# A change to a kernel

A Trainium2 kernel in raw Bass. Each change is traced through the code before it is run; then its result is given, and at the end why.

## The inputs

From the reference program:

~~~python
kernel_name = 'mk_seq_postln_d1_jaxref_r8_3904c6'
_drawn_inputs = setup_inputs
def setup_inputs(seed: int=0):
    np.random.seed(seed)
    _w = jnp.asarray
    def _L0_attn_setup():
        import jax, jax.numpy as jnp
        import numpy as np
        D_MODEL, N_HEADS, BATCH, SEQ = (128, 16, 2, 256)
        def get_freqs(seq, n_dim):
            inv_freq = 1.0 / 10000.0 ** (jnp.arange(0, n_dim, 2, dtype=jnp.float32) / n_dim)
            pos = jnp.arange(seq, dtype=jnp.float32)
            return pos[:, None] * inv_freq[None, :]
        def rope(x, freq):
            cos = jnp.cos(freq)[None, :, None, :]
            sin = jnp.sin(freq)[None, :, None, :]
            x1, x2 = (x[..., ::2], x[..., 1::2])
            r1 = x1 * cos - x2 * sin
            r2 = x1 * sin + x2 * cos
            return jnp.stack([r1, r2], axis=-1).reshape(x.shape)
        key = jax.random.key(seed)
        ks = jax.random.split(key, 5)
        w_scale = 0.01
        return {'x': jax.random.normal(ks[0], (BATCH, SEQ, D_MODEL), dtype=jnp.float32), 'qw': jax.random.normal(ks[1], (D_MODEL, D_MODEL), dtype=jnp.float32) * w_scale, 'kw': jax.random.normal(ks[2], (D_MODEL, D_MODEL), dtype=jnp.float32) * w_scale, 'vw': jax.random.normal(ks[3], (D_MODEL, D_MODEL), dtype=jnp.float32) * w_scale, 'ow': jax.random.normal(ks[4], (D_MODEL, D_MODEL), dtype=jnp.float32) * w_scale}
    _L0_attn_in = _L0_attn_setup()
    def _L0_ffn_setup():
        import jax, jax.numpy as jnp
        import numpy as np
        B, S, D, F, E, K = (4, 256, 128, 512, 4, 2)
        key = jax.random.key(seed)
        k = jax.random.split(key, 6)
        x = jax.random.normal(k[0], (B, S, D), jnp.float32)
        router_w = jax.random.normal(k[1], (D, E), jnp.float32) * D ** (-0.5)
        router_b = jnp.zeros((E,), jnp.float32)
        w1 = jax.random.normal(k[2], (E, D, F), jnp.float32) * 0.02
        w3 = jax.random.normal(k[3], (E, D, F), jnp.float32) * 0.02
        w2 = jax.random.normal(k[4], (E, F, D), jnp.float32) * 0.02
        return {'x': x, 'router_w': router_w, 'router_b': router_b, 'w1': w1, 'w3': w3, 'w2': w2}
    _L0_ffn_in = _L0_ffn_setup()
    _d = {'L0_attn_x': _L0_attn_in['x'], 'L0_attn_qw': _L0_attn_in['qw'], 'L0_attn_kw': _L0_attn_in['kw'], 'L0_attn_vw': _L0_attn_in['vw'], 'L0_attn_ow': _L0_attn_in['ow'], 'L0_ffn_router_w': _L0_ffn_in['router_w'], 'L0_ffn_router_b': _L0_ffn_in['router_b'], 'L0_ffn_w1': _L0_ffn_in['w1'], 'L0_ffn_w3': _L0_ffn_in['w3'], 'L0_ffn_w2': _L0_ffn_in['w2']}
    _x0 = _d['L0_attn_x']
    _d['L0_attn_x'] = jax.random.normal(jax.random.fold_in(jax.random.key(seed), 1), (2, 1024, 128), dtype=_x0.dtype)
    del _x0
    return _d
def setup_inputs(seed=0):
    import zlib
    import numpy as np
    out = dict(_drawn_inputs(seed))
    spreads = {'L0_ffn_router_b': (0.0, 0.8)}
    factors = {'L0_attn_qw': 8.0,
     'L0_attn_kw': 8.0,
     'L0_attn_vw': 8.0,
     'L0_attn_ow': 8.0,
     'L0_ffn_router_w': 8.0,
     'L0_ffn_w1': 6.408,
     'L0_ffn_w3': 6.392,
     'L0_ffn_w2': 6.372}
    for name, (base, spread) in spreads.items():
        noise = np.random.default_rng([zlib.crc32(name.encode()), seed]).standard_normal(out[name].shape)
        drawn = base * np.exp(spread * noise) if base else spread * noise
        out[name] = jnp.asarray(drawn.astype(out[name].dtype))
    for name, factor in factors.items():
        out[name] = (out[name] * factor).astype(out[name].dtype)
    return out
~~~

## The kernel

This version passes the check below. Parts that the changes do not touch are left out, as marked.

~~~python
from contextlib import ExitStack
import numpy as np
import concourse.bass as bass
from concourse import mybir
F32 = mybir.dt.float32
F32R = mybir.dt.float32r
BF16 = mybir.dt.bfloat16
ALU = mybir.AluOpType
ACT = mybir.ActivationFunctionType
AX = mybir.AxisListType
P = 128
B, S, D = 2, 1024, 128
H = 16
DH = D // H
E, F = 4, 512
T = B * S
EPS = 1e-5
GH = 4
QD = P // GH
NG = H // GH
GROUPS = B * NG
CH = 512
NC = S // CH
CHUNKS = T // CH
TI = CH // P
# ... lines 26 to 38 left out
FT = F // P
UNITS = E * FT
# ... lines 41 to 48 left out
T_TILES = [(c, kt) for c in range(NC) for kt in range(TI * (c + 1))]
# ... lines 50 to 56 left out
SB = 3
TB = 2
HB = 4
PB = 4
C_STEPS = 15
# ... lines 62 to 73 left out
E_LAST = 3
# ... lines 75 to 134 left out
def steady_plan(order, done=0):
# ... lines 136 to 138 left out
    tiles, use, plan = iter(T_TILES[done + 1 if done else 0:]), iter(range(len(order))), []
# ... lines 140 to 154 left out
PROLOGUE = stage_plan(True, False)
STEADY = steady_plan(STEADY_ORDER)
assert [sum(x[0] == k for x in STEADY) for k in ("S", "T", "PV", "MROWS", "NORM")] == [NS, NT, NPV, 2, 2]
FIRST = steady_plan(FIRST_ORDER, done=TI - 1)
LAST = stage_plan(False, True)
SMALL = sum(x[0] in ("MROWS", "NORM") for x in STEADY)
STAGES = [PROLOGUE, FIRST] + [STEADY] * (GROUPS - 2) + [LAST]
JOBS = [(s, step) for s, plan in enumerate(STAGES) for step in plan if step[0] in ("S", "MROWS", "NORM")]
JOB = {x: i for i, x in enumerate(JOBS)}
NJOBS = len(JOBS)
# ... lines 165 to 167 left out
def last_norm(s, c):
    at = [JOB[x] for x in JOBS if x[1][:2] == ("NORM", c) and x[0] <= s
          and (x[0] < s or ("OCOPY", c, 0) in STAGES[s] and STAGES[s].index(x[1]) < STAGES[s].index(("OCOPY", c, 0)))]
    return at[-1] + 1 if at else 0
PIECE = 3 * E * F // (GROUPS - 2)
# ... lines 173 to 184 stand in the diff
    ctx = ExitStack()
    with ctx:
        def sb(name, shape, dt=F32):
            return ctx.enter_context(nc.sbuf_tensor(name, shape, dt))
        def sem(name):
            return ctx.enter_context(nc.semaphore(name))
# ... lines 191 to 195 left out
        bank = [*low, *(t[:, i, :] for t in t_bank for i in range(2)), o_bank, small_bank]
        job_bank = [low[0], low[1], small_bank]
        def halves(ch, e):
            parts = 2 if (ch, e) == (CHUNKS - 1, E - 1) else 1
            return [slice(k * CH // parts, (k + 1) * CH // parts) for k in range(parts)]
        def ring(s, step):
            return small_bank if s == GROUPS else job_bank[JOB[s, step] % SB]
# ... lines 203 to 208 stand in the diff
        tri = sb("tri", [P, 2, E * E])
        wqk = sb("wqk", [P, 4, D])
        wv, wo = sb("wv", [P, D]), sb("wo", [P, D])
        rw, rb = sb("rw", [P, E]), sb("rb", [P, E])
        xT = sb("xT", [P, T])
        x_res = sb("x_res", [P, T // P, D])
# ... lines 215 to 224 left out
        num = sb("num", [P, PB, GH, CH])
# ... lines 226 to 239 left out
        max_part = [sb(f"max_part{c}", [P, PARTS, NPR, NB], BF16) for c in range(NC)]
        max_rows = [sb(f"max_rows{c}", [NPR * PARTS * NB, P], BF16) for c in range(NC)]
        o_sb = [sb(f"o_sb{c}", [P, CH]) for c in range(NC)]
        rden = sb("rden", [P, NC, TI, GH])
        merged = sb("merged", [P, GROUPS + 1, S // P, QD])
        v_tok = sb("v_tok", [P, T // P, D])
# ... lines 246 to 264 stand in the diff
        ld_w = sem("ld_w")
        zeros_stored = sem("zeros_stored")
        ops_filled = sem("ops_filled")
        q_loaded = [[sem(f"q_loaded{u}{c}") for c in range(NC)] for u in range(2)]
        k_loaded = [[sem(f"k_loaded{u}{c}") for c in range(NC)] for u in range(2)]
        v_laid = [sem(f"v_laid{u}") for u in range(2)]
        rot_ready, proj_ready, turned, roped_ready, rest_ready = (sem(n) for n in (
            "rot_ready", "proj_ready", "turned", "roped_ready", "rest_ready"))
        part_ready = [sem(f"part_ready{r}") for r in range(PARTS)]
        last_z = sem("last_z")
        late_turned, late_step, late_ready = sem("late_turned"), sem("late_step"), sem("late_ready")
        parts_stored = [[sem(f"parts_stored{i}{x}") for x in "qk"] for i in range(CHUNKS)]
        v_proj, v_cleared, v_copied = (sem(n) for n in ("v_proj", "v_cleared", "v_copied"))
        job_ready, job_read = sem("job_ready"), sem("job_read")
        t_ready, t_exped = sem("t_ready"), sem("t_exped")
        masked, pv_done, o_copied = sem("masked"), sem("pv_done"), sem("o_copied")
        max_split, max_joined, split_step, ident_cast = sem("max_split"), sem("max_joined"), sem("split_step"), sem("ident_cast")
# ... lines 282 to 290 stand in the diff
        f_w2 = sem("f_w2")
        c_step, f_step = sem("c_step"), sem("f_step")
        f_var, f_rstd, f_z = sem("f_var"), sem("f_rstd"), sem("f_z")
        out_stored = sem("out_stored")
        def load_table(eng, c):
            cols = slice(c * CH, (c + 1) * CH)
            eng.dma_start(cos_sb[:, cols], cos_t[:, cols]).then_inc(ld_tab[c], 16)
            eng.dma_start(sin_sb[:, cols], sin_t[:, cols]).then_inc(ld_tab[c], 16)
# ... lines 299 to 308 left out
        def load_k(eng, n, u, c):
            cols = slice(c * CH, (c + 1) * CH)
# ... lines 311 to 315 left out
        def _(sp):
# ... lines 317 to 367 left out
            def stage(plan, s, u, load=False):
                n = s - 1
                v = 1 - u
                for step in plan:
                    if step[0] == "MROWS":
                        send_rows(s, step, u if step[1] == 0 else v)
                    if not load:
                        continue
                    if step == ("T", 1, 0, 0, 0):
                        sp.wait_ge(t_ready, NT * n + SEG_T[0])
                        if s + 1 == NG:
                            for ch in range(NC, CHUNKS):
                                for stored in parts_stored[ch]:
                                    sp.wait_ge(stored, PARTS * 16)
                        load_q(sp, s + 1, v, 0)
                        if s == 2:
                            for block_n in range(PROJ_FIRST, 2 * CHUNKS):
                                store(block_n)
                    if step == ("T", 1, TI, 0, 0):
                        sp.wait_ge(t_ready, NT * n + T_END[2 * TI - 1])
                        load_k(sp, s + 1, v, 0)
                        sp.wait_ge(w_split, 1 + n)
                        sp.dma_start(w_raw[:, :], w_all[:, bass.ds(n * PIECE, PIECE)]).then_inc(ld_w, 16)
                    if step == ("END",):
# ... lines 392 to 404 stand in the diff
            for credit in (w_split,):
                pool.sem_inc(credit, 1)
            pool.memset(q_flat[0][:, :].bitcast(F32), 0.0).then_inc(ops_filled, 1)
            pool.memset(k_op[0][:, :, :], 1.0).then_inc(ops_filled, 1)
# ... lines 409 to 412 left out
            def late_block(k):
                n, r = PROJ_FIRST + k // LATE_STEPS, k % LATE_STEPS
                at = n - PROJ_FIRST
                cols = slice(n // 2 % NC * CH, (n // 2 % NC + 1) * CH)
# ... lines 417 to 452 left out
            def split_max(s, c):
                first = 5 * (NC * s + c)
# ... lines 455 to 469 left out
            def stage(plan, n, u, split=False):
                done = 0
                for step in plan:
                    if step[0] == "S":
                        done += 1
                        if done in (SEG_S[0], NS):
                            split_max(n + 1, done // NS)
                        if (n + 1, done) in LATE_AT:
                            late_block(LATE_AT.index((n + 1, done)))
                    if 0 <= n < GROUPS - 1 and step == ("T", 1, 1, 0, 0):
                        pool.wait_ge(pv_done, PB + NPV * n)
                        lay_v((n + 1) % NG, (n + 1) // NG, u)
                    if step[0] == "C":
                        between(0, step[1], first=True)
                    if step[0] == "E":
                        experts(0, step[1])
                    if step[0] != "T":
                        continue
                    _, c, kt, h, ahead = step
                    if kt >= TI * c and h + 1 == GH // t_heads(c, kt):
                        t = T_TILES.index((c, kt))
                        off = t_off(c, kt)
                        pool.wait_ge(t_exped, TB + NT * (n + ahead) + T_END[t])
                        tile = num[:, t % PB, :, off:off + P]
                        pool.affine_select(out=tile, in_=tile, compare_op=ALU.is_ge, fill=0.0, base=0,
                                           pattern=[[0, GH], [1, P]], channel_multiplier=-1)\
                            .then_inc(masked, 1)
                    if split and step == ("T", 1, 0, 1, 0):
                        pool.wait_ge(w_hi_done, n)
                        pool.tensor_tensor(w_lo[:, bass.ds((n - 1) * PIECE, PIECE)], w_raw[:, :],
                                           w_hi[:, bass.ds((n - 1) * PIECE, PIECE)].bitcast(F32), ALU.subtract)\
                            .then_inc(w_split, 1)
# ... lines 502 to 506 left out
            pool.wait_ge(v_cleared, 4)
            pool.wait_ge(v_copied, NC)
            lay_v(0, 0, 0)
            stage(PROLOGUE, -1, 0)
# ... lines 511 to 520 stand in the diff
            def experts(ch, n):
                if 1 <= n <= UNITS and not (ch == CHUNKS - 1 and n == UNITS):
                    m = n - 1
                    pool.wait_ge(f_hi, ch * UNITS + m + 1)
                    pool.wait_ge(f_w2, ch * UNITS + m + 1)
                    pool.tensor_tensor(hid_lo[:, m % HB, :], hid[:, m % HB, :], hid_hi[:, m % HB, :].bitcast(F32),
# ... lines 527 to 550 stand in the diff
        def _(act):
# ... lines 552 to 558 stand in the diff
                pair = wqk[:, i, :].rearrange("p (n two) -> p n two", two=2)
                turn = wqk[:, i + 1, :].rearrange("p (n two) -> p n two", two=2)
                act.activation(turn[:, :, 0], pair[:, :, 1], ACT.Copy, scale=-1.0)
                act.activation(turn[:, :, 1], pair[:, :, 0], ACT.Copy).then_inc(rot_ready, 1)
            def copy_v(ch):
                act.wait_ge(v_proj, ch + 1)
                act.activation(v_tok[:, ch * TI:(ch + 1) * TI, :].rearrange("p k d -> p (k d)"),
                               bank[2][:, :], ACT.Copy).then_inc(v_copied, 1)
            def second_part(n):
                act.wait_ge(rest_ready, n + 1)
                act.activation(rope_part(n, 1), roped[:, n % 2, :], ACT.Copy).then_inc(part_ready[1], 1)
            def first_part(n):
                act.wait_ge(roped_ready, n + 1)
                act.activation(rope_part(n, 0), roped[:, n % 2, :], ACT.Copy).then_inc(part_ready[0], 1)
# ... lines 573 to 604 left out
            def stage(plan, n, split=False):
# ... lines 606 to 644 left out
            def between(ch, b, c, r):
                turns = bank[7]
                if r == 0:
                    act.wait_ge(job_read, SB + NJOBS)
                    act.wait_ge(c_mgt, 1 + ch)
                    act.activation(mg_w[:, :].rearrange("p (i g r) -> p i g r", i=TI, g=NG),
                                   merged[:, bass.ds(b * NG + 1, NG), bass.ds(c * TI, TI), :]
                                   .rearrange("p g i r -> p i g r"), ACT.Copy).then_inc(c_mg, 1)
                if r == 1:
                    act.wait_ge(c_mgt, 1 + ch + 1)
                    act.wait_ge(c_y, 1 + ch)
                    act.activation(mg_t[:, :], turns[:, :], ACT.Copy).then_inc(c_mgs, 1)
                if r == 7:
                    act.wait_ge(c_x1t, 1 + ch + 1)
                    act.activation(x1_hi[ch], turns[:, :], ACT.Copy).then_inc(c_hi, 1)
# ... lines 660 to 670 stand in the diff
                    act.activation(gate_w[:, :, :], logits[:, :, :], ACT.Tanh).then_inc(c_tanh, 1)
            def experts_hi(ch, n):
                if 1 <= n <= UNITS:
                    m = n - 1
                    act.wait_ge(f_hid, ch * UNITS + m + 1 + 2)
                    act.wait_ge(f_w2, ch * UNITS + m + 1)
                    act.activation(hid_hi[:, m % HB, :], hid[:, m % HB, :], ACT.Copy).then_inc(f_hi, 1)
            def experts_silu(ch, n):
                if n < UNITS:
# ... lines 680 to 708 stand in the diff
            act.wait_ge(last_z, 1)
            act.dma_start(out[T - CH // 2:T, :].rearrange("(t p) d -> p t d", p=P), z_sb[:, TI // 2:TI, :])\
                .then_inc(out_stored, 16)
# ... lines 712 to 718 stand in the diff
                steps[0] += 1
                ins.then_inc(dve_step, 1)
                dve.wait_ge(dve_step, steps[0])
# ... lines 722 to 727 stand in the diff
            for u in range(2):
                dve.memset(v_op[u][:, :, :, DH:DH + 1], 1.0).then_inc(v_cleared, 1)
            def first_rest(n):
                dve.wait_ge(part_ready[0], n + 1)
                dve.tensor_tensor(roped[:, n % 2, :], roped[:, n % 2, :], rope_part(n, 0), ALU.subtract)\
                    .then_inc(rest_ready, 1)
            def turns_of(n):
                c = n // 2 % NC
                cols = slice(c * CH, (c + 1) * CH)
# ... lines 737 to 766 left out
            def stage(plan, s, chain):
                seen, done = set(), 0
                for step in plan:
                    if step[0] == "S":
                        _, c, prs, j, half = step
# ... lines 772 to 798 left out
                    if step[0] == "NORM":
# ... lines 800 to 804 left out
                        dve.wait_ge(dve_step, chain + 1)
                        chain = chain + 1
                        dve.tensor_tensor(
# ... lines 808 to 810 left out
                            ALU.mult).then_inc(job_read, 1)
# ... lines 812 to 815 left out
            CHAIN_0, CHAIN = 0, NC
            base = steps[0]
            stage(PROLOGUE, 0, base)
            for s in range(1, GROUPS):
                stage(STAGES[s], s, base + CHAIN_0 + (s - 1) * CHAIN)
            last_base = base + CHAIN_0 + (GROUPS - 1) * CHAIN
# ... lines 822 to 834 stand in the diff
            def between(ch, r, first=False):
                C_CHAIN = 1 + 2 * TI + 12
                turns = bank[0] if first else bank[7]
                def then(ins, k):
                    ins.then_inc(c_step, 1)
                    dve.wait_ge(c_step, ch * C_CHAIN + k)
                k = 1 + 2 * TI
                if first and r == 0:
                    dve.wait_ge(job_read, SB + LAST_JOBS)
                    dve.wait_ge(c_mgt, 1 + ch)
                    dve.tensor_copy(mg_w[:, :].rearrange("p (i g r) -> p i g r", i=TI, g=NG),
                                    merged[:, 1:1 + NG, 0:TI, :].rearrange("p g i r -> p i g r")).then_inc(c_mg, 1)
                if first and r == 1:
                    dve.wait_ge(c_mgt, 1 + ch + 1)
                    dve.wait_ge(c_y, 1 + ch)
                    dve.tensor_copy(mg_t[:, :], turns[:, :]).then_inc(c_mgs, 1)
                if r == 1:
                    dve.wait_ge(c_y, 1 + ch + 1)
                    then(dve.tensor_tensor(resid[:, :], turns[:, :],
                                           x_res[:, bass.ds(ch * TI, TI), :].rearrange("p i d -> p (i d)"), ALU.add), 1)
# ... lines 855 to 866 stand in the diff
                if r == 7:
                    dve.wait_ge(c_hi, 1 + ch + 1)
                    dve.tensor_tensor(x1_lo[ch], turns[:, :],
                                      x1_hi[ch].bitcast(F32), ALU.subtract).then_inc(c_lo, 1)
                a = logits[:, :, :].unsqueeze(2).broadcast_to([P, TI, E, E])
                z = logits[:, :, :].unsqueeze(3).broadcast_to([P, TI, E, E])
# ... lines 873 to 875 left out
                if first and r == 8:
                    dve.wait_ge(c_log, 1 + ch)
                    dve.wait_ge(c_lo, 1 + ch + 1)
                    dve.tensor_copy(x1_tw[:, :], turns[:, :]).then_inc(c_x1s, 1)
                if r == 9:
                    dve.wait_ge(c_log, 1 + ch + 1)
# ... lines 882 to 899 left out
                if r == C_STEPS - 1:
                    dve.wait_ge(c_tanh, ch + 1)
                    dve.tensor_scalar(gate_w[:, :, :], gate_w[:, :, :], 0.5, 0.5, ALU.mult, ALU.add)\
                        .then_inc(c_done, 1)
                    dve.wait_ge(c_done, 1 + 2 * ch + 1)
                    dve.tensor_tensor(gates[:, bass.ds(ch * TI, TI), :], gate_w[:, :, :], chosen[:, :, :],
                                      ALU.mult).then_inc(c_done, 1)
                    dve.wait_ge(c_done, 1 + 2 * ch + 2)
            def experts(ch, n):
                if n < UNITS:
                    dve.wait_ge(f_silu, ch * UNITS + n + 1)
                    dve.wait_ge(f_lo, ch * UNITS + n + 1)
                    dve.tensor_tensor(hid[:, n % HB, :], bank[2 * (n % 2) + 1][:, :], silu_sb[:, n % 2, :],
                                      ALU.mult).then_inc(f_hid, 1)
                if ch == CHUNKS - 1 and n == UNITS:
                    m = n - 1
                    dve.wait_ge(f_lo, HB + ch * UNITS + m)
                    dve.wait_ge(f_hi, ch * UNITS + m + 1)
# ... lines 918 to 961 stand in the diff
        def _(pe):
            pe.wait_ge(causal_cleared, 1)
            for _ in range(WARM):
                pe.matmul(o_bank[:, 0:CH - QB], causal[:, 0:P], causal[:, 0:CH - QB], start=True, stop=True)
            for credit in (c_mgt, c_y, c_log, c_x1t):
                pe.sem_inc(credit, 1)
# ... lines 968 to 1000 left out
            def stage(plan, s, u, turn_u):
# ... lines 1002 to 1008 left out
                for step in plan:
                    if step[0] == "S":
                        _, c, prs, j, half = step
# ... lines 1012 to 1061 left out
                    if step[0] == "MROWS":
                        _, c, use = step
                        g = s if (c == 0 or plan is PROLOGUE) else n
                        pe.wait_ge(max_split, NC * g + c + 1)
                        pe.wait_ge(job_read, JOB[s, step] + (SB if s == GROUPS else 1))
# ... lines 1067 to 1069 left out
                    if step[0] == "NORM":
                        _, c, use = step
                        mine = c == 0 or use == SMALL - 1
                        pe.wait_ge(o_copied, 1 + NC * n + ((c + 1) if mine else 0))
                        pe.wait_ge(job_read, JOB[s, step] + (SB if s == GROUPS else 1))
                        for i in range(TI):
                            ins = pe.transpose(ring(s, step)[:, i * P:(i + 1) * P], o_sb[c][:, i * P:(i + 1) * P],
                                               ident[:, :])
                        ins.then_inc(job_ready, 1)
                    if step[0] == "C":
                        between(0, step[1] - 1, first=True)
                    if step[0] == "E":
# ... lines 1082 to 1088 stand in the diff
                if s == 0:
                    pe.wait_ge(ops_filled, 6)
            def between(ch, r, first=False):
                turns = bank[0] if first else bank[7]
                if r == 0:
                    pe.wait_ge(c_mg, ch + 1)
                    pe.wait_ge(c_top, 1 + ch)
                    for i in range(TI):
                        ins = pe.transpose(turns[:, i * P:(i + 1) * P], mg_w[:, i * P:(i + 1) * P], ident[:, :])
                    ins.then_inc(c_mgt, 1)
                if r == 1:
                    pe.wait_ge(c_mgs, 1 + ch + 1)
                    for i in range(TI):
                        ins = pe.matmul(turns[:, i * D:(i + 1) * D], mg_t[:, i * P:(i + 1) * P], wo[:, :],
                                        start=True, stop=True)
                    ins.then_inc(c_y, 1)
                if r == 6:
                    pe.wait_ge(c_x1, 1 + ch + 1)
                    for i in range(TI):
                        ins = pe.transpose(turns[:, i * P:(i + 1) * P], x1_w[:, i * P:(i + 1) * P], ident[:, :])
                    ins.then_inc(c_x1t, 1)
                if r == 8:
                    pe.wait_ge(c_x1s, ch + 1)
                    for i in range(TI):
                        ins = pe.matmul(turns[:, i * E:(i + 1) * E], x1_tw[:, i * P:(i + 1) * P], rw[:, :],
                                        start=True, stop=True)
                    ins.then_inc(c_log, 1)
            def experts(ch, n):
# ... lines 1117 to 1126 left out
                if W2_LAG <= n < UNITS + W2_LAG:
                    m = n - W2_LAG
                    e, f = divmod(m, FT)
                    if f == 0:
                        pe.wait_ge(f_eo, ch * E + e + 1)
                    pe.wait_ge(f_hi, ch * UNITS + m + 1)
                    at = slice(2 * E * F + m * P, 2 * E * F + (m + 1) * P)
                    for k, (ws, hs) in enumerate(((w_hi, hid_hi), (w_lo, hid_hi), (w_hi, hid_lo))):
                        if k == 2:
                            pe.wait_ge(f_lo, ch * UNITS + m + 1 + HB)
# ... lines 1137 to 1163 stand in the diff
    import concourse.bacc as bacc
    from concourse.bass_utils import run_bass_kernel_spmd
    x = np.ascontiguousarray(inputs["L0_attn_x"])
    tokens = x.reshape(T, D)
    w1 = inputs["L0_ffn_w1"].transpose(1, 0, 2).reshape(D, E * F)
# ... lines 1169 to 1192 left out
~~~

## The check

Each version is built for the chip and then run in the instruction-level simulator with its race detector on. The run must end, and the outputs must be finite and agree with the reference within bounds. A version can fail by a data race, a semaphore race, a deadlock, NaN or inf, wrong values, a read of memory that it has not written, or a refusal by the build. The simulator fills memory that was never written with NaN and refuses most reads of bytes that still belong to an earlier tile. The race detector takes semaphore waits and drains, with what follows from them, as order. Queue order serves between TensorE's matmuls and transposes, except in the row-tile case below; on another engine it does not order a compute instruction's write after an earlier compute instruction's read, whatever the distance. It also counts as data races, when nothing orders them, two engines on one PSUM bank and 32-partition quadrant, reads included; two matmuls from different row tiles of one tiling mode into one bank and quadrant; and two Pool instructions in which different Q7 cores both read or both write the same 16 partitions, the cores being counted from each operand's start partition. A wait on an engine's compute instruction covers its earlier compute instructions. Most reads of SBUF or PSUM bytes last written under another tensor's name are refused, padding included.

## Change 1, to the kernel above

~~~diff
--- before.py
+++ after.py
@@ -173,12 +173,16 @@
 assert NPV % PB == 0
 W2_LAG = 3
 EO_STEP = FT - 1 + W2_LAG
-TR_STEP = Y_STEP = EO_STEP + 1
-STAT_STEP = Y_STEP + UNITS - FT + 1
+TR_STEP = EO_STEP + UNITS - FT + 1
+STAT_STEP = TR_STEP + 1
 VAR_STEP = RSTD_STEP = STAT_STEP + 1
 Z_STEP = VAR_STEP + 1
 HEAD = Z_STEP + 1 - UNITS
-assert C_STEPS <= UNITS and Y_STEP + UNITS > Z_STEP
+NEXT_AT = E_LAST
+def next_steps(n, i):
+    r = n - NEXT_AT
+    return [(i + 1 + r // UNITS, r % UNITS)] if i + 1 + r // UNITS < CHUNKS else []
+assert C_STEPS <= UNITS and EO_STEP + UNITS >= Z_STEP
 def transformer_block(nc, x_tok, x_feat, qw, kw, vw, ow, router_w, router_b, w_all,
                       cos_t, sin_t, ident_d, mask_d, tri_d, out):
     nc.disable_value_cache = True
@@ -203,6 +207,7 @@
         q_dram = nc.dram_tensor("q_scratch", (B * H * DH, PRODUCTS, S), BF16).ap()
         k_dram = nc.dram_tensor("k_scratch", (B * H * DH, PRODUCTS, S), BF16).ap()
         z_dram = nc.dram_tensor("zeros", (PARTS, S), BF16).ap()
+        g_dram = nc.dram_tensor("gate_scratch", (E, T), F32).ap()
         turns_sb = sb("turns_sb", [P, 2, S])
         cos_sb, sin_sb = turns_sb[:, 0, :], turns_sb[:, 1, :]
         ident, ident_b = sb("ident", [P, P]), sb("ident_b", [P, P], BF16)
@@ -246,19 +251,22 @@
         mg_w, mg_t, x1_w, x1_tw = (sb(n, [P, CH]) for n in ("mg_w", "mg_t", "x1_w", "x1_tw"))
         resid = sb("resid", [P, CH])
         causal, masked_s = resid, (mg_w, mg_t, x1_w)
-        x1 = xT[:, :].rearrange("p (t d) -> p t d", d=D)
         x1_hi = [q_flat[0][:, ch * CH:(ch + 1) * CH] for ch in range(CHUNKS)]
         x1_lo = [k_flat[ch // 2][:, ch % 2 * CH:(ch % 2 + 1) * CH] for ch in range(CHUNKS)]
-        stats, mv = sb("stats", [P, TI, 6]), sb("mv", [P, TI, 2])
-        veps, rstd, minus_half = sb("veps", [P, TI]), sb("rstd", [P, TI]), sb("minus_half", [P, TI])
+        stats, y_stats = (sb(n, [P, TI, 6]) for n in ("stats", "y_stats"))
+        mv, y_mv = (sb(n, [P, TI, 2]) for n in ("mv", "y_mv"))
+        veps, rstd, y_veps, y_rstd = (sb(n, [P, TI]) for n in ("veps", "rstd", "y_veps", "y_rstd"))
+        minus_half = sb("minus_half", [P, TI])
         logits = sb("logits", [P, TI, E])
         gt, ge = sb("gt", [P, TI, E, E]), sb("ge", [P, TI, E, E])
         rank, chosen = sb("rank", [P, TI, E]), sb("chosen", [P, TI, E])
         top, gate_w, second = sb("top", [P, TI]), sb("gate_w", [P, TI, E]), sb("second", [P, TI])
         gates = sb("gates", [P, T // P, E])
         hid_hi, hid_lo = q_flat[1][:, :].rearrange("p (n t) -> p n t", n=HB), sb("hid_lo", [P, HB, CH], F32R)
-        hid, silu_sb, eo_sb = num[:, 0, :, :], num[:, 1, 0:2, :], num[:, 1, 2:4, :]
-        y_sb, z_sb = (num[:, 2, i, :].rearrange("p (i d) -> p i d", i=TI) for i in range(2))
+        hid, silu_sb, gated = num[:, 0, :, :], num[:, 1, 0:2, :], num[:, 1, 2:4, :]
+        sum_t = num[:, 2, 0, :]
+        y_sb, z_sb = (num[:, 2, i, :].rearrange("p (i d) -> p i d", i=TI) for i in (2, 1))
+        gate_rows = [turns_sb[:, :, :].rearrange("p n (h t) -> p (n h) t", t=CH), num[:, 3, :, :]]
         ld_proj, ld_v, ld_res, ld_small = (sem(n) for n in ("ld_proj", "ld_v", "ld_res", "ld_small"))
         ld_tab = [sem(f"ld_tab{c}") for c in range(NC)]
         ld_x = [sem(f"ld_x{ch}") for ch in range(CHUNKS)]
@@ -282,9 +290,11 @@
         rows_loaded = [sem(f"rows_loaded{c}") for c in range(NC)]
         dve_step = sem("dve_step")
         w_split, w_hi_done, causal_cleared = sem("w_split"), sem("w_hi_done"), sem("causal_cleared")
-        c_mg, c_mgt, c_mgs, c_y, c_var, c_rstd, c_x1, c_x1t, c_hi, c_log, c_lo, c_tanh, c_store, c_top = (
+        c_mg, c_mgt, c_mgs, c_y, c_var, c_rstd, c_x1, c_x1t, c_hi, c_log, c_lo, c_tanh, c_top = (
             sem(n) for n in ("c_mg", "c_mgt", "c_mgs", "c_y", "c_var", "c_rstd", "c_x1", "c_x1t",
-                             "c_hi", "c_log", "c_lo", "c_tanh", "c_store", "c_top"))
+                             "c_hi", "c_log", "c_lo", "c_tanh", "c_top"))
+        g_stored, half_out = sem("g_stored"), sem("half_out")
+        g_loaded = [sem(f"g_loaded{i}") for i in range(2)]
         c_done, c_x1s = sem("c_done"), sem("c_x1s")
         f_ab, f_silu, f_hid, f_hi, f_lo, f_eo, f_tr, f_y = (sem(n) for n in (
             "f_ab", "f_silu", "f_hid", "f_hi", "f_lo", "f_eo", "f_tr", "f_y"))
@@ -392,13 +402,30 @@
                         sp.wait_ge(t_ready, NT * n + NT)
                         load_q(sp, s + 1, v, 1)
                         load_k(sp, s + 1, v, 1)
-            for s in range(1, GROUPS + 1):
-                stage(STAGES[s], s, s % 2, load=s < GROUPS - 1)
-            for ch in range(0, CHUNKS):
+            def spread_gates(ch):
+                cols = slice(ch * CH, (ch + 1) * CH)
+                sp.wait_ge(c_done, 1 + 2 * ch + 2)
+                for e in range(E):
+                    sp.dma_start(g_dram[e, cols].rearrange("(t p) -> p t", p=P),
+                                 gates[:, ch * TI:(ch + 1) * TI, e:e + 1].rearrange("p t e -> p (t e)"),
+                                 allow_slow_non_contiguous=True)\
+                        .then_inc(g_stored, 16)
+                sp.wait_ge(g_stored, 16 * E * (ch + 1))
+                sp.dma_start(gate_rows[ch % 2][:, :, :], g_dram[:, cols].partition_broadcast(P))\
+                    .then_inc(g_loaded[ch % 2], 16)
+            def store_out(ch):
                 tiles = TI // 2 if ch == CHUNKS - 1 else TI
                 sp.wait_ge(f_z, 1 + ch + 1)
                 sp.dma_start(out[ch * CH:ch * CH + tiles * P, :].rearrange("(t p) d -> p t d", p=P), z_sb[:, 0:tiles, :])\
                     .then_inc(out_stored, 16)
+            for s in range(1, GROUPS + 1):
+                stage(STAGES[s], s, s % 2, load=s < GROUPS - 1)
+            for ch in range(0, CHUNKS):
+                spread_gates(ch)
+                if ch == 0:
+                    continue
+                store_out(ch - 1)
+            store_out(CHUNKS - 1)
             sp.wait_ge(out_stored, 16 * (CHUNKS + 1) + 16)
         @block.gpsimd
         def _(pool):
@@ -511,10 +538,6 @@
             for n in range(GROUPS - 1):
                 stage(STAGES[n + 1], n, 1 - n % 2, split=n > 0)
             def between(ch, r, first=False):
-                if first and r == 9:
-                    pool.wait_ge(c_x1, 1 + ch + 1)
-                    pool.tensor_copy(x1[:, ch * TI:(ch + 1) * TI, :].rearrange("p i d -> p (i d)"), x1_w[:, :])\
-                        .then_inc(c_store, 1)
                 if r == 3:
                     pool.wait_ge(c_var, ch + 1)
                     pool.tensor_tensor(rstd[:, :], veps[:, :], minus_half[:, :], ALU.pow).then_inc(c_rstd, 1)
@@ -527,24 +550,28 @@
                                        ALU.subtract).then_inc(f_lo, 1)
                 if n == RSTD_STEP:
                     pool.wait_ge(f_var, ch + 1)
-                    pool.tensor_tensor(rstd[:, :], veps[:, :], minus_half[:, :], ALU.pow).then_inc(f_rstd, 1)
+                    pool.tensor_tensor(y_rstd[:, :], y_veps[:, :], minus_half[:, :], ALU.pow).then_inc(f_rstd, 1)
                 if ch == CHUNKS - 1 and n == Z_STEP:
                     pool.wait_ge(out_stored, ch * 16 + 16)
+                    pool.wait_ge(half_out, 1)
                     pool.wait_ge(f_rstd, ch + 1)
                     for i in range(TI // 2, TI):
-                        ins = pool.tensor_scalar(z_sb[:, i, :], y_sb[:, i, :], mv[:, i, 0:1], rstd[:, i:i + 1],
+                        ins = pool.tensor_scalar(z_sb[:, i, :], y_sb[:, i, :], y_mv[:, i, 0:1], y_rstd[:, i:i + 1],
                                                  ALU.subtract, ALU.mult)
                     ins.then_inc(last_z, 1)
             pool.wait_ge(ops_filled, 6)
             stage(LAST, GROUPS - 1, 0)
             for n in range(E_LAST, HEAD):
                 experts(0, n)
+                for step in next_steps(n, 0):
+                    between(*step)
             for i in range(0, CHUNKS - 1):
                 for n in range(HEAD, HEAD + UNITS):
                     if n >= UNITS:
                         experts(i + 1, n - UNITS)
                     experts(i, n)
-                    between(i + 1, n - HEAD)
+                    for step in next_steps(n, i):
+                        between(*step)
             for n in range(HEAD, Z_STEP + 1):
                 experts(CHUNKS - 1, n)
         @block.scalar
@@ -552,7 +579,7 @@
             for w, i in ((qw, 0), (kw, 2)):
                 act.dma_start(wqk[:, i, :], w).then_inc(ld_proj, 16)
             load_table(act, 0)
-            for credit in (c_hi, c_mgs, c_store, o_copied):
+            for credit in (c_hi, c_mgs, o_copied):
                 act.sem_inc(credit, 1)
             act.wait_ge(ld_proj, 32)
             for i in (0, 2):
@@ -660,11 +687,8 @@
                 if r == 8:
                     act.wait_ge(c_log, 1 + ch)
                     act.wait_ge(c_lo, 1 + ch + 1)
+                    act.wait_ge(f_y, (ch - 1) * E + 1)
                     act.activation(x1_tw[:, :], turns[:, :], ACT.Copy).then_inc(c_x1s, 1)
-                if r == 9:
-                    act.wait_ge(c_x1, 1 + ch + 1)
-                    act.activation(x1[:, bass.ds(ch * TI, TI), :].rearrange("p i d -> p (i d)"), x1_w[:, :], ACT.Copy)\
-                        .then_inc(c_store, 1)
                 if r == 12:
                     act.wait_ge(c_top, 1 + ch + 1)
                     act.wait_ge(c_done, ch * 2 + 1)
@@ -680,29 +704,30 @@
                     act.wait_ge(f_ab, ch * UNITS + n + 1)
                     act.wait_ge(f_hid, ch * UNITS + n + 1)
                     act.activation(silu_sb[:, n % 2, :], bank[2 * (n % 2)][:, :], ACT.Silu).then_inc(f_silu, 1)
-                if n >= EO_STEP and (n - EO_STEP) % FT == 0 and n < EO_STEP + UNITS:
-                    e = (n - EO_STEP) // FT
-                    act.wait_ge(f_w2, ch * UNITS + (FT * (e + 1) + HB))
-                    act.wait_ge(f_tr, ch * E + e + 1)
-                    for half in halves(ch, e):
-                        act.activation(eo_sb[:, e % 2, half], bank[4 + e % 2][:, half], ACT.Copy).then_inc(f_eo, 1)
-            act.sem_inc(f_eo, 2)
+                if ch == CHUNKS - 1 and n == STAT_STEP:
+                    act.wait_ge(f_tr, CHUNKS + 1)
+                    act.activation(y_sb[:, TI // 2:TI, :].rearrange("p i d -> p (i d)"), bank[7][:, CH // 2:CH], ACT.Copy)\
+                        .then_inc(half_out, 1)
             stage(LAST, GROUPS - 1)
+            def both(n, i):
+                steps = next_steps(n, i)
+                for ch, r in steps:
+                    if r == 1:
+                        between(ch, ch // NC, ch % NC, r)
+                experts_hi(i, n)
+                if n >= UNITS:
+                    experts_hi(i + 1, n - UNITS)
+                for ch, r in steps:
+                    if r != 1:
+                        between(ch, ch // NC, ch % NC, r)
+                experts_silu(i, n)
+                if n >= UNITS:
+                    experts_silu(i + 1, n - UNITS)
             for n in range(E_LAST, HEAD):
-                experts_hi(0, n)
-                experts_silu(0, n)
+                both(n, 0)
             for i in range(0, CHUNKS - 1):
                 for n in range(HEAD, HEAD + UNITS):
-                    if n == HEAD + 1:
-                        between(i + 1, (i + 1) // NC, (i + 1) % NC, 1)
-                    experts_hi(i, n)
-                    if n >= UNITS:
-                        experts_hi(i + 1, n - UNITS)
-                    if n != HEAD + 1:
-                        between(i + 1, (i + 1) // NC, (i + 1) % NC, n - HEAD)
-                    experts_silu(i, n)
-                    if n >= UNITS:
-                        experts_silu(i + 1, n - UNITS)
+                    both(n, i)
             for n in range(HEAD, Z_STEP + 1):
                 experts_hi(CHUNKS - 1, n)
                 experts_silu(CHUNKS - 1, n)
@@ -712,7 +737,7 @@
         @block.vector
         def _(dve):
             dve.memset(causal[:, 0:CH - QB], 0.0).then_inc(causal_cleared, 1)
-            for credit in (c_lo, c_done, c_x1, c_top, f_y, f_z):
+            for credit in (c_lo, c_done, c_x1, c_top, f_z):
                 dve.sem_inc(credit, 1)
             steps = [0]
             def step_done(ins, looped=None):
@@ -722,6 +747,7 @@
             dve.sem_inc(job_read, SB)
             dve.sem_inc(f_hid, 2)
             dve.sem_inc(f_lo, HB)
+            dve.sem_inc(f_eo, 2)
             for u in range(2):
                 dve.memset(v_op[u][:, :, :, :], 0.0).then_inc(v_cleared, 1)
             dve.wait_ge(v_cleared, 2)
@@ -822,13 +848,13 @@
             def statistics(src, step_sem):
                 for i in range(TI):
                     dve.bn_stats(stats[:, i, :], src(i)).then_inc(step_sem, 1)
-            def variance(step_sem, chain, var_sem):
+            def variance(step_sem, chain, var_sem, stats, mv, veps):
                 for i in range(TI):
                     dve.wait_ge(step_sem, chain + (i + 1))
                     dve.bn_aggr(mv[:, i, :], stats[:, i, :]).then_inc(step_sem, 1)
                 dve.wait_ge(step_sem, chain + 2 * TI)
                 dve.tensor_scalar(veps[:, :], mv[:, :, 1], EPS, None, ALU.add).then_inc(var_sem, 1)
-            def normalise(src, dst, done_sem, tiles=TI):
+            def normalise(src, dst, done_sem, mv, rstd, tiles=TI):
                 for i in range(tiles):
                     ins = dve.tensor_scalar(dst(i), src(i), mv[:, i, 0:1], rstd[:, i:i + 1], ALU.subtract, ALU.mult)
                 ins.then_inc(done_sem, 1)
@@ -855,12 +881,11 @@
                 if r == 2:
                     statistics(lambda i: resid[:, i * D:(i + 1) * D], c_step)
                 if r == 3:
-                    variance(c_step, ch * C_CHAIN + 1, c_var)
+                    variance(c_step, ch * C_CHAIN + 1, c_var, stats, mv, veps)
                 if r == 5:
                     dve.wait_ge(c_x1t, 1 + ch)
-                    dve.wait_ge(c_store, 1 + ch)
                     dve.wait_ge(c_rstd, ch + 1)
-                    normalise(lambda i: resid[:, i * D:(i + 1) * D], lambda i: x1_w[:, i * D:(i + 1) * D], c_x1)
+                    normalise(lambda i: resid[:, i * D:(i + 1) * D], lambda i: x1_w[:, i * D:(i + 1) * D], c_x1, mv, rstd)
                 if first and r == 7:
                     dve.wait_ge(c_x1t, 1 + ch + 1)
                     dve.tensor_copy(x1_hi[ch], turns[:, :]).then_inc(c_hi, 1)
@@ -918,44 +943,51 @@
                     dve.wait_ge(f_w2, ch * UNITS + m + 1)
                     dve.tensor_tensor(hid_lo[:, m % HB, :], hid[:, m % HB, :], hid_hi[:, m % HB, :].bitcast(F32),
                                       ALU.subtract).then_inc(f_lo, 1)
-                if n >= Y_STEP and (n - Y_STEP) % FT == 0 and n < Y_STEP + UNITS:
-                    e = (n - Y_STEP) // FT
-                    dve.wait_ge(f_y, 1 + ch * E + e)
+                if n >= EO_STEP and (n - EO_STEP) % FT == 0 and n < EO_STEP + UNITS:
+                    e = (n - EO_STEP) // FT
                     if e == 0:
-                        dve.wait_ge(f_z, ch + 1)
-                        dve.wait_ge(c_store, 1 + ch + 1)
+                        dve.wait_ge(g_loaded[ch % 2], 16 * (ch // 2 + 1))
+                        dve.wait_ge(c_x1s, ch + 1)
+                    dve.wait_ge(f_w2, ch * UNITS + FT * (e + 1) + HB)
+                    for k, half in enumerate(halves(ch, e)):
+                        dve.tensor_tensor(gated[:, e % 2, half], bank[4 + e % 2][:, half], gate_rows[ch % 2][:, e, half],
+                                          ALU.mult).then_inc(f_eo, 1)
+                    for k, half in enumerate(halves(ch, e)):
+                        dve.wait_ge(f_eo, 2 + ch * E + e + 1 + k)
+                        if e > 0:
+                            dve.wait_ge(f_y, ch * E + e)
+                        dve.tensor_tensor(sum_t[:, half], gated[:, e % 2, half], (sum_t if e else x1_tw)[:, half],
+                                          ALU.add).then_inc(f_y, 1)
+                if n == STAT_STEP:
                     for i in range(TI):
-                        k = i * P // (halves(ch, e)[0].stop)
-                        if i * P == halves(ch, e)[k].start:
-                            dve.wait_ge(f_tr, ch * E + e + 1 + 2 + k)
-                        before = y_sb[:, i, :] if e else \
-                            x1[:, bass.ds(ch * TI + i, 1), :].rearrange("p i d -> p (i d)")
-                        ins = dve.scalar_tensor_tensor(
-                            y_sb[:, i, :], bank[6 + k][:, i * D:(i + 1) * D],
-                            gates[:, bass.ds(ch * TI + i, 1), e:e + 1].rearrange("p i e -> p (i e)"),
-                            before, ALU.mult, ALU.add)
-                    ins.then_inc(f_y, 1)
-                if n == STAT_STEP:
-                    dve.wait_ge(f_y, 1 + ch * E + E)
-                    statistics(lambda i: y_sb[:, i, :], f_step)
+                        k = i * P // halves(ch, E - 1)[0].stop
+                        if i == 0:
+                            dve.wait_ge(f_tr, ch + 1)
+                        if k == 1 and i == TI // 2:
+                            dve.wait_ge(half_out, 1)
+                        dve.bn_stats(y_stats[:, i, :], y_sb[:, i, :] if k else bank[6][:, i * D:(i + 1) * D])\
+                            .then_inc(f_step, 1)
                 if n == VAR_STEP:
-                    variance(f_step, ch * (2 * TI), f_var)
+                    variance(f_step, ch * (2 * TI), f_var, y_stats, y_mv, y_veps)
                 if n == Z_STEP:
                     dve.wait_ge(out_stored, ch * 16 + 16)
                     dve.wait_ge(f_rstd, ch + 1)
-                    normalise(lambda i: y_sb[:, i, :], lambda i: z_sb[:, i, :], f_z,
-                              TI // 2 if ch == CHUNKS - 1 else TI)
+                    normalise(lambda i: bank[6][:, i * D:(i + 1) * D], lambda i: z_sb[:, i, :], f_z,
+                              y_mv, y_rstd, TI // 2 if ch == CHUNKS - 1 else TI)
             dve.wait_ge(ld_small, 16 * 6)
             dve.wait_ge(ld_res, 16 * CHUNKS)
             stage(LAST, GROUPS, last_base)
             for n in range(E_LAST, HEAD):
                 experts(0, n)
+                for step in next_steps(n, 0):
+                    between(*step)
             for i in range(0, CHUNKS - 1):
                 for n in range(HEAD, HEAD + UNITS):
                     if n >= UNITS:
                         experts(i + 1, n - UNITS)
                     experts(i, n)
-                    between(i + 1, n - HEAD)
+                    for step in next_steps(n, i):
+                        between(*step)
             for n in range(HEAD, Z_STEP + 1):
                 experts(CHUNKS - 1, n)
         @block.tensor
@@ -1082,7 +1114,6 @@
                         if step[1] == 0:
                             pe.wait_ge(c_top, 2)
                             pe.sem_inc(f_w2, HB)
-                            pe.sem_inc(f_tr, 2)
                         experts(0, step[1])
             for s in range(GROUPS):
                 stage(STAGES[s], s, s % 2, s // 2 + 1)
@@ -1137,27 +1168,29 @@
                         ins = pe.matmul(bank[4 + e % 2][:, :], ws[:, at], hs[:, m % HB, :],
                                         start=f == 0 and k == 0, stop=f == FT - 1 and k == 2)
                     ins.then_inc(f_w2, 1)
-                if n >= TR_STEP and (n - TR_STEP) % FT == 0 and n < TR_STEP + UNITS:
-                    e = (n - TR_STEP) // FT
-                    pe.wait_ge(f_y, 1 + ch * E + e)
-                    for k, half in enumerate(halves(ch, e)):
-                        pe.wait_ge(f_eo, ch * E + e + 1 + 2 + k)
+                if n == TR_STEP:
+                    pe.wait_ge(f_z, ch + 1)
+                    for k, half in enumerate(halves(ch, E - 1)):
+                        pe.wait_ge(f_y, (ch + 1) * E + k)
                         for i in range(half.start, half.stop, P):
-                            ins = pe.transpose(bank[6 + k][:, i:i + P], eo_sb[:, e % 2, i:i + P], ident[:, :])
+                            ins = pe.transpose(bank[6 + k][:, i:i + P], sum_t[:, i:i + P], ident[:, :])
                         ins.then_inc(f_tr, 1)
             pe.wait_ge(job_read, SB + LAST_JOBS)
             pe.wait_ge(w_split, 1 + GROUPS - 2)
             pe.wait_ge(ld_small, 16 * 6)
             stage(LAST, GROUPS, 0, 0)
+            pe.wait_ge(job_read, SB + NJOBS)
             for n in range(E_LAST, HEAD):
                 experts(0, n)
-            pe.wait_ge(job_read, SB + NJOBS)
+                for step in next_steps(n, 0):
+                    between(*step)
             for i in range(0, CHUNKS - 1):
                 for n in range(HEAD, HEAD + UNITS):
                     if n >= UNITS:
                         experts(i + 1, n - UNITS)
                     experts(i, n)
-                    between(i + 1, n - HEAD)
+                    for step in next_steps(n, i):
+                        between(*step)
             for n in range(HEAD, Z_STEP + 1):
                 experts(CHUNKS - 1, n)
 def kernel(**inputs):
~~~

### Trace

1. The hunks in order.
- Constants: EO_STEP=6, TR_STEP=19, STAT=20, VAR=RSTD=21, Z=22, HEAD=7; NEXT_AT=3 and `next_steps`.
- New DRAM `g_dram` (E, T).
- Buffers: `x1` dropped; `y_stats`, `y_mv`, `y_veps`, `y_rstd` added; `gated`, `sum_t`, `y_sb`, `z_sb` are slices of `num`; `gate_rows` is `turns_sb` / `num[:, 3]`.
- Semaphores: `c_store` out; `g_stored`, `half_out`, `g_loaded[2]` in.
- SP: `spread_gates`, `store_out`, new order.
- Pool: x1 copy out, `y_*` operands, `half_out` wait, shifted `between`.
- Act: f_y wait at r 8, r 9 copy out, expert output copy out, half copy of bank 7, `both`.
- DVE: `f_eo` credit 2, no `f_y` credit, gated multiply, `sum_t` sum, statistics and Z from bank 6.
- PE: no `f_tr` credit, one transpose set per chunk, `job_read` wait earlier.

2. Schedule. HEAD=22+1-16=7. n=3..6 at i=0 gives (1, 0..3); n=7..18 gives (i+1, 4..15); n=19..22 gives (i+2, 0..3). At i=2, n=19 yields i+1+1=4, dropped. Each chunk 1..3 gets r 0..15 once. The assertion 22>=22 holds.

3. Does PE write bank 7 too early? `between(1, 0)` at n=3 transposes into bank 7, used by the jobs of LAST. `pe.wait_ge(job_read, SB + NJOBS)` now stands before the loop. DVE issues all those job reads in its stage LAST, needing nothing of PE's n>=3. Later r=0 waits `c_top >= 1+ch`, produced after the previous logits left bank 7. Closed.

4. Can the earlier `between` deadlock? At n=3, Act does hi(m=2), needing f_hid 5 (credit 2 plus three), then r=0, then silu(3). PE issues its share of n=3 before waiting on c_mg 2. At n=4 Act takes r=1 first: c_mgt 3 comes from PE at n=3, c_y 2 is met. PE r=1 then gets c_mgs 3, and DVE r=1 gets c_y 3. A middle trip, n=10: Act r=7 needs c_x1t from PE n=9, which needs c_x1 from DVE n=8; silu(10) follows. DVE's hid(10) waits for silu(10), and its r=7 comes after. At n=22, DVE experts(i+1, 6) needs f_w2 for m=3, whose f_lo comes from Pool at n=20. No cycle appears.

5. Gate transport. `sp.wait_ge(c_done, 1 + 2*ch + 2)` is 3, 5, 7, 9: the credit plus two per chunk, so `gates` is written. Four stores of 16 and a wait at 64*(ch+1) reach the full count. That is the ordering the Trainium skill's DMA page asks for before a DMA reads what others wrote. `"(t p) -> p t"` puts token t*128+p at its place, and the broadcast load is [P, 4, 512], the shape of `gate_rows`. The source merge `"p t e -> p (t e)"` has e of size 1 and t step 4, so it can be expressed as one dimension of step 4. Many small descriptors are slow, about 512 per store, far below the 65,535 limit.

6. Is `gate_rows` overwritten while in use? Row 0 is `turns_sb`; late rope results were stored by SP at s=2, before this. Row 1 is in `num`, loaded after c_done 5, when attention is over. Chunk 2 reloads row 0 after c_done 7. That increment comes from DVE after its chunk 0 multiplies, the last being at i=0, n=18. A wait on it covers the earlier reads. The g_loaded waits are 16, 16, 32, 32; chunk 2's load cannot start before DVE passed chunk 0's wait. No semaphore race.

7. SP order: gates 0, gates 1, store 0, gates 2, store 1, gates 3, store 2, store 3. DVE at i=0, n=22 first takes experts(1, 6), needing gates 1, which precede store 0. It then does Z(0), which gives f_z 2 and releases store 0. Z(1) needs out_stored 32, from store 0. Gates 2 need c_done at i=1, n=17, after store 0 is released. The final chunk follows the same pattern and does not hang.

8. Banks 4 and 5. DVE waits `f_w2 >= 16*ch + 4*(e+1) + 4`; for ch 0, e 0 that is 8: credit 4 and W2 m=0..3, the last at PE n=6. PE reuse waits `f_eo >= 4*ch+e+1`; e=2 needs 3, credit 2 plus the first product. Only one PSUM input enters the multiply, as the Trainium skill's PSUM page requires. The output is in SBUF.

9. Same-engine hazards of `gated` and `sum_t`. The sum waits its own `f_eo` 2+4ch+e+1+k, so `gated` has been written. For e>0 it also waits `f_y >= 4ch+e`, covering the previous sum. Writing gated[0] at e=2 follows the wait for e=0's sum, made during e=1. Across chunks, gated[1] and `sum_t` are reused after STAT's `f_tr >= ch+1`. PE signals that only after f_y 4(ch+1) and its reads of `sum_t`. STAT of ch falls at DVE n=20, before EO of ch+1 at n=22. Closed.

10. `x1_tw` as residual. It holds features by tokens, as the expert output does. Chunk 0 is copied by DVE, c_x1s 1; later ones by Act. Act waits `f_y >= (ch-1)*4+1`: for ch=1, at n=11, value 1 comes from DVE n=6; for ch=2 value 5 comes at i=0, n=22. PE's logits read of the old chunk is covered by c_log 1+ch. No overwrite, no cycle.

11. Bank 6. PE waits f_z ch+1 (credit and Z of ch-1), then f_y 4, 8, 12, 16. f_tr reaches 1, 2, 3, then 4 and 5. DVE waits ch+1. Z reads bank 6 before f_z, so the next transposes are ordered. Tokens return to the partitions, D to columns.

12. Last chunk halves. The f_y values are 16 and 17; PE uses 16+k. The second half goes to bank 7 columns 256..511, after DVE has read its logits. Act waits f_tr 5 and copies to y_sb tiles 2, 3, then gives half_out. DVE k=0,0,1,1 waits half_out at i=2; Pool waits it too. Pool writes z tiles 2, 3, DVE tiles 0, 1. `out_stored` 64 is credit 16 plus three stores, with the final total 96.

13. Statistics buffers. r=2,3 of chunk i+2 run at n=21,22, beside VAR and Z; the separate `y_*` set keeps them apart. y_mv for ch+1 is rewritten after f_tr, which PE gives after f_z, so Z's reads are covered. y_veps is released by the f_rstd wait. y_rstd is written by Pool after f_var of ch+1, later on DVE than Z of ch. `mv` is reused after c_hi, which hangs on c_x1.

14. Removed `c_store`. Its waits protected x1_w and `x1`. `x1` is gone, and x1_w is now read only by PE, covered by `c_x1t >= 1+ch`. Growth is four small tiles and three semaphores net; the full sums are left out.

15. The riskiest new access is Act's write of the single `x1_tw` beside DVE's late residual read, closed by `act.wait_ge(f_y, (ch - 1) * E + 1)`. Next is the reload of `gate_rows`, closed by c_done. What remains is unseen lines and the acceptance of the strided gate store. The forecast is a pass.

Verdict before the run: it passes the check (chance of passing: 84 in 100).

### Result

The version passed the check.

## Why change 1 passed

A near version failed with a data race:

~~~text
RaceCondition: Single-core race (core 0)
WRITE(mv) without proper synchronization with prior op READ(mv) which is DVE instruction #831, but this WRITE is only synchronized with DVE instructions through #829.
Prior Instruction I-3110 : DVE TensorScalarPtr wait:S[f_rstd]>=1 out=[dt.float32@num_set+4608:[[8192, 128], [1, 128]]] in=[dt.float32@o_bank_set:[[512, 128], [1, 128]], dt.float32@mv_set:[[8, 128], [1, 1]], dt.float32@rstd_set:[[4, 128], [1, 1]]] op0=AluOpType.subtract reverse0=False op1=AluOpType.mult reverse1=False apply_transpose=False is_tensor_scalar_addr=False is_scalar_tensor_tensor=False is_tensor_tensor_scan=False negate_second_output=False 
[cut]
~~~

From that version to this one (the hunks that bear on the fault; 2 others are left out):

~~~diff
--- before.py
+++ after.py
@@ -254,6 +254,8 @@
         x1_hi = [q_flat[0][:, ch * CH:(ch + 1) * CH] for ch in range(CHUNKS)]
         x1_lo = [k_flat[ch // 2][:, ch % 2 * CH:(ch % 2 + 1) * CH] for ch in range(CHUNKS)]
-        stats, mv = sb("stats", [P, TI, 6]), sb("mv", [P, TI, 2])
-        veps, rstd, minus_half = sb("veps", [P, TI]), sb("rstd", [P, TI]), sb("minus_half", [P, TI])
+        stats, y_stats = (sb(n, [P, TI, 6]) for n in ("stats", "y_stats"))
+        mv, y_mv = (sb(n, [P, TI, 2]) for n in ("mv", "y_mv"))
+        veps, rstd, y_veps, y_rstd = (sb(n, [P, TI]) for n in ("veps", "rstd", "y_veps", "y_rstd"))
+        minus_half = sb("minus_half", [P, TI])
         logits = sb("logits", [P, TI, E])
         gt, ge = sb("gt", [P, TI, E, E]), sb("ge", [P, TI, E, E])
@@ -847,5 +849,5 @@
                 for i in range(TI):
                     dve.bn_stats(stats[:, i, :], src(i)).then_inc(step_sem, 1)
-            def variance(step_sem, chain, var_sem):
+            def variance(step_sem, chain, var_sem, stats, mv, veps):
                 for i in range(TI):
                     dve.wait_ge(step_sem, chain + (i + 1))
@@ -853,5 +855,5 @@
                 dve.wait_ge(step_sem, chain + 2 * TI)
                 dve.tensor_scalar(veps[:, :], mv[:, :, 1], EPS, None, ALU.add).then_inc(var_sem, 1)
-            def normalise(src, dst, done_sem, tiles=TI):
+            def normalise(src, dst, done_sem, mv, rstd, tiles=TI):
                 for i in range(tiles):
                     ins = dve.tensor_scalar(dst(i), src(i), mv[:, i, 0:1], rstd[:, i:i + 1], ALU.subtract, ALU.mult)
@@ -880,9 +882,9 @@
                     statistics(lambda i: resid[:, i * D:(i + 1) * D], c_step)
                 if r == 3:
-                    variance(c_step, ch * C_CHAIN + 1, c_var)
+                    variance(c_step, ch * C_CHAIN + 1, c_var, stats, mv, veps)
                 if r == 5:
                     dve.wait_ge(c_x1t, 1 + ch)
                     dve.wait_ge(c_rstd, ch + 1)
-                    normalise(lambda i: resid[:, i * D:(i + 1) * D], lambda i: x1_w[:, i * D:(i + 1) * D], c_x1)
+                    normalise(lambda i: resid[:, i * D:(i + 1) * D], lambda i: x1_w[:, i * D:(i + 1) * D], c_x1, mv, rstd)
                 if first and r == 7:
                     dve.wait_ge(c_x1t, 1 + ch + 1)
@@ -960,14 +962,17 @@
                     for i in range(TI):
                         k = i * P // halves(ch, E - 1)[0].stop
-                        if i * P == halves(ch, E - 1)[k].start:
-                            dve.wait_ge(f_tr, ch + 1 + k)
-                        dve.bn_stats(stats[:, i, :], bank[6 + k][:, i * D:(i + 1) * D]).then_inc(f_step, 1)
+                        if i == 0:
+                            dve.wait_ge(f_tr, ch + 1)
+                        if k == 1 and i == TI // 2:
+                            dve.wait_ge(half_out, 1)
+                        dve.bn_stats(y_stats[:, i, :], y_sb[:, i, :] if k else bank[6][:, i * D:(i + 1) * D])\
+                            .then_inc(f_step, 1)
                 if n == VAR_STEP:
-                    variance(f_step, ch * (2 * TI), f_var)
+                    variance(f_step, ch * (2 * TI), f_var, y_stats, y_mv, y_veps)
                 if n == Z_STEP:
                     dve.wait_ge(out_stored, ch * 16 + 16)
                     dve.wait_ge(f_rstd, ch + 1)
                     normalise(lambda i: bank[6][:, i * D:(i + 1) * D], lambda i: z_sb[:, i, :], f_z,
-                              TI // 2 if ch == CHUNKS - 1 else TI)
+                              y_mv, y_rstd, TI // 2 if ch == CHUNKS - 1 else TI)
             dve.wait_ge(ld_small, 16 * 6)
             dve.wait_ge(ld_res, 16 * CHUNKS)
~~~

The weakest place is DVE at `i = 0`, `n = 22`. `experts(0, 22)` normalises chunk 0, then `next_steps` gives `between(2, 3)`, whose `bn_aggr` writes a mean/variance tile. That `bn_aggr` waits on `c_step`, which the r = 2 `bn_stats` raised at `n = 21`, before Z.

In the near version both used `mv`. The message names the read: `wait:S[f_rstd]>=1`, input `o_bank_set`, `mv_set` at tile 0, output at `num_set+4608`, which is `z_sb` tile 0. That is chunk 0's first Z instruction, #831. The write was ordered only through #829. The writer is not named; likely it is the first `bn_aggr` of `between(2, 3)`.

This version keeps the two apart with `y_mv`, passed in `variance(f_step, ch * (2 * TI), f_var, y_stats, y_mv, y_veps)` and in `normalise`. `y_mv` is next written after `f_tr`, which PE raises only after `f_z`.

The deciding rule is the check's, and the message shows it: DVE queue order does not order a write after an earlier read. The kernel before the change used one `mv`, but there r = 3 of chunk i + 2 came at `n = 10` of the next trip, with the `f_z` wait of the next sum between. The near version's `bn_stats` wait and source also differ; the message does not concern them.

The trace in hindsight. Step 13 decided it: r = 2 and 3 of chunk i + 2 fall at n = 21 and 22 beside VAR and Z, and the `y_*` set separates them. Its account of `y_mv` reuse through `f_tr` and `f_z` also recounts right. Step 15 ranked `x1_tw` and the `gate_rows` reload as riskiest, while the near version broke at `mv`. Step 6 rests partly on left-out lines, the body of `store`, and step 14 on left-out uses of `masked_s`, which holds `x1_w`. The pass settles, for the check, the strided gate store, the absence of a deadlock and the space total; a chip is not run.

To carry over. When a change moves one chunk's steps beside another chunk's tail on the same Vector queue, check each small shared tile, such as mean and variance, for a completion wait between the old read and the new write, or for separate buffers.
